# A change to a kernel

A Trainium2 kernel in Tile for eight cores. Each change is traced through the code before it is run; then its result is given, and at the end why.

## The inputs

From the reference program:

~~~python
kernel_name = 'mk_conv_attn_hybrid_d2_conv_nchw256_r4_57004c'
~~~

The reference program's inputs, by name, type and shape, before any split over the cores:

~~~text
x: bfloat16 [8, 64, 56, 56]
L0_conv_weight: bfloat16 [64, 576]
L1_attn_Wq: bfloat16 [64, 64]
L1_attn_bq: bfloat16 [64]
L1_attn_Wk: bfloat16 [64, 64]
L1_attn_bk: bfloat16 [64]
L1_attn_Wv: bfloat16 [64, 64]
L1_attn_bv: bfloat16 [64]
L1_ffn_gate_w: bfloat16 [64, 16]
L1_ffn_gate_b: bfloat16 [16]
L1_ffn_w1: bfloat16 [16, 64, 128]
L1_ffn_w2: bfloat16 [16, 64, 128]
L1_ffn_w3: bfloat16 [16, 128, 64]
~~~

## The kernel

This version passes the check below.

~~~python
import numpy as np
import concourse.bass as bass
from concourse import mybir
BF = mybir.dt.bfloat16
F32 = mybir.dt.float32
FH = mybir.dt.float16
I32 = mybir.dt.int32
U16 = mybir.dt.uint16
AF = mybir.ActivationFunctionType
ALU = mybir.AluOpType
AX = mybir.AxisListType
HW = 3136
NB = 7
QB = 448
NK = 25
TT_ = 112
E = 16
def input_shard_spec():
    return {"x": (("core_a", "core_b", "hbm"), None, None, None)}
def bc(ap, dim, n):
    u = ap.unsqueeze(dim)
    s = list(u.shape)
    s[dim] = n
    return u.broadcast_to(s)
def kernel(tc, ins, outs):
    nc = tc.nc
    V, S, G, P, Y = nc.vector, nc.scalar, nc.gpsimd, nc.tensor, nc.sync
    x = ins["x"][0].rearrange("c h w -> c (h w)")
    out = outs[0]
    ident_np = np.eye(128, dtype=np.float32)
    cent_np = np.zeros((128, 64), np.float32)
    cent_np[:64] = np.eye(64) - 1.0 / 64
    g4_np = np.zeros((128, 128), np.float32)
    for p in range(128):
        for m in range(128):
            if p // 4 == (m % 64) // 2:
                g4_np[p, m] = 0.25
    cf_np = np.concatenate([ident_np, g4_np], axis=1)
    cb_np = np.concatenate([ident_np, cent_np], axis=1)
    st_np = np.zeros((128, 64), np.float32)
    st_np[:64], st_np[64:] = np.eye(64), np.eye(64)
    cb_np = np.concatenate([cb_np, st_np], axis=1)
    cf_d = nc.inline_tensor(cf_np, name="cf_const")
    cb_d = nc.inline_tensor(cb_np, name="cb_const")
    ch_np, CH = consts16()
    ch_d = nc.inline_tensor(ch_np, name="ch_const")
    cr_np = np.zeros((128, 135), np.float32)
    for p in range(112):
        cr_np[p, p % 16:128:16] = 1
        cr_np[p, 128 + p // 16] = 1
    cr_d = nc.inline_tensor(cr_np, name="cr_const")
    from contextlib import ExitStack
    with ExitStack() as st:
        cst = st.enter_context(tc.sbuf_pool(name="cst", bufs=1))
        big = st.enter_context(tc.sbuf_pool(name="big", bufs=1))
        wk = st.enter_context(tc.sbuf_pool(name="wk", bufs=2))
        pS = st.enter_context(tc.psum_pool(name="ps_s", bufs=2))
        pU = st.enter_context(tc.psum_pool(name="ps_u", bufs=1))
        pM = st.enter_context(tc.psum_pool(name="ps_m", bufs=1))
        turn, spare = [0], [False]
        def bank(name):
            turn[0] = (turn[0] + 1) % (4 if spare[0] else 3)
            if turn[0] == 3:
                return pU.tile([128, 512], F32, name=name, tag="U")
            return pM.tile([128, 512], F32, name=name, tag="m%d" % turn[0])
        def bank2(name):
            return pS.tile([128, 2, 512], F32, name=name, tag="sp")
        pst = ExitStack()
        pro = pst.enter_context(tc.sbuf_pool(name="pro", bufs=1))
        x128 = pro.tile([128, 1568], BF, name="x128")
        Y.dma_start(out=x128[:], in_=x.rearrange("c (t f) -> (c t) f", t=2))
        xr = big.tile([128, HW], BF, name="xr")
        cf = cst.tile([128, 256], F32, name="cf")
        G.dma_start(out=cf[:], in_=cf_d[:, :])
        cb = cst.tile([128, 256], BF, name="cb")
        G.dma_start(out=cb[:], in_=cb_d[:, :])
        cw = cst.tile([64, 576], BF, name="cw")
        S.dma_start(out=cw[:], in_=ins["L0_conv_weight"][:, :])
        identf, g4 = cf[:, 0:128], cf[:, 128:256]
        ident, cent = cb[:, 0:128], cb[0:64, 128:192]
        stk = cb[:, 192:256]
        qkv = cst.tile([64, 3, 64], BF, name="qkv")
        for i, n in enumerate(("Wq", "Wk", "Wv")):
            Y.dma_start(out=qkv[:, i, :], in_=ins["L1_attn_" + n][:, :])
        bqv = cst.tile([64, 1], BF, name="bqv")
        Y.dma_start(out=bqv[:], in_=ins["L1_attn_bq"][:].unsqueeze(1))
        S.dma_start(out=xr[0:64, :], in_=x)
        Y.dma_start(out=xr[64:128, :], in_=x)
        warm = cst.tile([128, 512], BF, name="warm")
        V.memset(warm[:], 0.0)
        onesf = cst.tile([128, 1], F32, name="onesf")
        G.memset(onesf[:], 1.0)
        eps5 = cst.tile([128, 1], F32, name="eps5")
        G.memset(eps5[:], 1e-5)
        sq0 = cst.tile([128, 1], F32, name="sq0")
        S.activation(sq0[:], eps5[:], AF.Sqrt)
        xp = pro.tile([128, 58, 58], FH, name="xp")
        G.memset(xp[0:64, 0, :], 0.0)
        G.memset(xp[0:64, 57, :], 0.0)
        G.memset(xp[64:128, 56:58, :], 0.0)
        G.memset(xp[:, :, 0:1], 0.0)
        G.memset(xp[:, :, 57:58], 0.0)
        tT = big.tile([64, HW], FH, name="tT")
        xaug = big.tile([128, NK, 64], FH, name="xaug")
        G.memset(xaug[:, :, 63:64], 1.0)
        kT = big.tile([128, HW], FH, name="kT")
        qT = big.tile([128, HW], FH, name="qT")
        lq = cst.tile([64, 2, 64], FH, name="lq")
        waug = cst.tile([128, 65], F32, name="waug")
        G.memset(waug[:], 0.0)
        ch = cst.tile([128, ch_np.shape[1]], FH, name="ch")
        cr = cst.tile([128, 135], F32, name="cr")
        gw = cst.tile([128, E], BF, name="gw")
        gb = cst.tile([128, E], BF, name="gb")
        wpad = cst.tile([128, 2, E, 256], BF, name="wpad")
        w3d = cst.tile([128, E, 2, 64], BF, name="w3d")
        K = {n: ch[0:p_, o_:o_ + w_] for n, (p_, o_, w_) in CH.items()}
        PEe = mybir.EngineType.PE
        ms = ExitStack()
        ms.enter_context(tc.manual_schedule(engines={PEe, mybir.EngineType.Activation}))
        def heat(n, rhs):
            for _ in range(n):
                P.matmul(wb[:], warm[:, 0:128], rhs, start=True, stop=True)
        bst = cst.tile([128, 4, 6], F32, name="bst")
        for i in range(4):
            V.bn_stats(bst[:, i, :], x128[:, i * 392:(i + 1) * 392])
        mv = cst.tile([128, 2], F32, name="mv")
        V.bn_aggr(mv[:], bst[:].rearrange("p a b -> p (a b)"))
        V.scalar_tensor_tensor(mv[:, 1:2], mv[:, 0:1], mv[:, 0:1], mv[:, 1:2], op0=ALU.mult, op1=ALU.add)
        wb = bank("warm")
        heat(8, warm[:])
        cps = bank("cps")[:].bitcast(BF).rearrange("p (k o) -> p k o", o=64)
        cwv = cw[:].rearrange("o (c t) -> o c t", t=9)
        for kw in range(3):
            P.transpose(cps[0:64, kw, :], cwv[:, :, kw], ident[0:64, 0:64])
            P.transpose(cps[0:64, 3 + kw, :], cwv[:, :, 6 + kw], ident[0:64, 0:64])
            P.transpose(cps[64:128, kw, :], cwv[:, :, 3 + kw], ident[0:64, 0:64])
        gps = bank("gps")
        P.matmul(gps[:, 0:2], g4, mv[:], start=True, stop=True)
        gs = cst.tile([128, 2], F32, name="gs")
        V.tensor_copy(gs[:], gps[:, 0:2])
        gv = cst.tile([128, 4], F32, name="gv")
        V.scalar_tensor_tensor(gv[:, 0:1], gs[:, 0:1], gs[:, 0:1], gs[:, 1:2], op0=ALU.mult, op1=ALU.subtract)
        S.activation(gv[:, 1:2], gv[:, 0:1], AF.Sqrt, bias=eps5[:], scale=-1.0)
        V.reciprocal(gv[:, 2:3], gv[:, 1:2])
        V.scalar_tensor_tensor(gv[:, 3:4], gs[:, 0:1], -1.0, gv[:, 2:3], op0=ALU.mult, op1=ALU.mult)
        cwt = cst.tile([128, 6, 64], BF, name="cwt")
        V.tensor_copy(cwt[0:64, :, :], cps[0:64, 0:6, :])
        V.tensor_copy(cwt[64:128, 0:3, :], cps[64:128, 0:3, :])
        heat(7, xr[:, 0:512])
        xr3 = xr[:].rearrange("p (h w) -> p h w", h=56)
        cuts = [0, 17, 33, 49, 56]
        for s_ in range(4):
            lo, hi = cuts[s_], cuts[s_ + 1]
            V.tensor_scalar(xp[0:64, 1 + lo:1 + hi, 1:57], xr3[0:64, lo:hi], gv[0:64, 2:3], gv[0:64, 3:4], op0=ALU.mult, op1=ALU.add)
            if s_ < 2:
                S.activation(xp[64:128, lo:hi, 1:57], xr3[64:128, lo:hi], AF.Identity, scale=gv[64:128, 2:3], bias=gv[64:128, 3:4])
            else:
                V.tensor_scalar(xp[64:128, lo:hi, 1:57], xr3[64:128, lo:hi], gv[64:128, 2:3], gv[64:128, 3:4], op0=ALU.mult, op1=ALU.add)
        wqa = cst.tile([64, 64], F32, name="wqa")
        wka = cst.tile([64, 64], F32, name="wka")
        wva = cst.tile([64, 64], F32, name="wva")
        for dst, i in ((wqa, 0), (wka, 1), (wva, 2)):
            G.tensor_tensor(dst[:], qkv[:, i, :], qkv[:, i, 63:64].broadcast_to([64, 64]), op=ALU.subtract)
        G.tensor_copy(wqa[:, 63:64], bqv[:])
        wp = pU.tile([128, 512], F32, name="wp", tag="U")
        gm = [cst.tile([64, 64], F32, name=f"gm{i}") for i in range(4)]
        bnd = cst.tile([64, 2], F32, name="bnd")
        g4s = cst.tile([64, 64], F32, name="g4s")
        cv = cst.tile([64, 1], F32, name="cv")
        fl = cst.tile([1, 4], F32, name="fl")
        fli = cst.tile([1, 1], I32, name="fli")
        def bound():
            P.matmul(wp[0:64, 0:64], wqa[:], wka[:], start=True, stop=True)
            P.matmul(wp[0:64, 64:128], qkv[:, 0, :], qkv[:, 1, :], start=True, stop=True)
            P.matmul(wp[0:64, 320:321], qkv[:, 1, :], bqv[:], start=True, stop=True)
            V.tensor_scalar(lq[:], bc(wp[0:64, 0:64], 1, 2), 0.125, None, op0=ALU.mult)
            V.tensor_scalar(gm[0][:], wp[0:64, 64:128], 0.125, None, op0=ALU.mult)
            yield
            for i in range(3):
                P.matmul(wp[0:64, 128 + 64 * i:192 + 64 * i], gm[i][:], gm[i][:], start=True, stop=True)
                V.tensor_copy(gm[i + 1][:], wp[0:64, 128 + 64 * i:192 + 64 * i])
                yield
            V.tensor_tensor(g4s[:], gm[3][:], gm[3][:], op=ALU.mult)
            V.tensor_reduce(bnd[:, 0:1], g4s[:], axis=AX.X, op=ALU.add)
            V.tensor_scalar(cv[:], wp[0:64, 320:321], 0.125, None, op0=ALU.mult)
            V.tensor_tensor(bnd[:, 1:2], cv[:], cv[:], op=ALU.mult)
            yield
            P.matmul(wp[0:1, 322:324], onesf[0:64, :], bnd[:], start=True, stop=True)
            V.tensor_scalar(fl[:, 0:1], wp[0:1, 322:323], 0.0281, None, op0=ALU.is_le)
            V.tensor_scalar(fl[:, 1:2], wp[0:1, 323:324], 5.2, None, op0=ALU.is_le)
            V.tensor_tensor(fl[:, 2:3], fl[:, 0:1], fl[:, 1:2], op=ALU.mult)
            V.tensor_copy(fli[:], fl[:, 2:3])
            yield
            for g in range(2):
                P.matmul(wp[g * 64:(g + 1) * 64, 324:388], wva[:], identf[0:64, 0:64], start=True, stop=True)
            V.tensor_copy(waug[0:63, 0:64], wp[0:63, 324:388])
            V.tensor_copy(waug[64:127, 0:64], wp[64:127, 324:388])
            for g in (63, 127):
                G.dma_start(out=waug[g:g + 1, 0:64], in_=ins["L1_attn_bv"][:].unsqueeze(0))
                Y.dma_start(out=waug[g:g + 1, 64:65], in_=cf[0:1, 0:1])
        bnd_ = bound()
        ngs = [2, 2, 2, 1]
        kks = [[(7 * s_ + i, 128 if 7 * s_ + i < 24 else 64) for i in range(7 if s_ < 3 else 4)] for s_ in range(4)]
        cpt, xct, kpt, vst = {}, {}, {}, {}
        def conv(s_):
            cp = cpt[s_] = bank("cp")
            for k in range(6):
                for g in range(ngs[s_]):
                    b = 2 * s_ + g
                    o = cp[g * 64:(g + 1) * 64, 0:QB]
                    if k < 3:
                        P.matmul(o, cwt[:, k, :], xp[:, 8 * b:8 * b + 8, k:k + 56], start=(k == 0), stop=False)
                    else:
                        P.matmul(o, cwt[0:64, k, :], xp[0:64, 8 * b + 2:8 * b + 10, k - 3:k - 3 + 56], start=False, stop=(k == 5))
            for g in range(ngs[s_]):
                b = 2 * s_ + g
                if g == 0:
                    V.tensor_copy(tT[:, b * QB:(b + 1) * QB], cp[0:64, 0:QB])
                else:
                    S.copy(tT[:, b * QB:(b + 1) * QB], cp[64:128, 0:QB])
        def center(s_):
            xct[s_] = bank("xc")[:, 0:QB].rearrange("p (i c) -> p i c", c=64)
            for i, (k, m) in enumerate(kks[s_]):
                P.matmul(xct[s_][0:m, i, :], xr[0:64, k * 128:k * 128 + m], cent, start=True, stop=False)
                P.matmul(xct[s_][0:m, i, :], tT[:, k * 128:k * 128 + m], cent, start=False, stop=True)
        def spans(s_):
            return [(0, 7, 128)] if s_ < 3 else [(0, 3, 128), (3, 4, 64)]
        def norm_a(s_):
            vst[s_] = wk.tile([128, 3, 7], F32, name="vs")
            sq = wk.tile([128, 7, 64], F32, name="sq")
            for i0, i1, m in spans(s_):
                S.activation(sq[0:m, i0:i1, :], xct[s_][0:m, i0:i1, :], AF.Square)
                V.tensor_reduce(vst[s_][0:m, 0, i0:i1], sq[0:m, i0:i1, :], axis=AX.X, op=ALU.add)
        def norm_b(s_):
            vs = vst[s_]
            for i0, i1, m in spans(s_):
                S.activation(vs[0:m, 1, i0:i1], vs[0:m, 0, i0:i1], AF.Sqrt, bias=eps5[0:m, :], scale=1.0 / 64)
                V.reciprocal(vs[0:m, 2, i0:i1], vs[0:m, 1, i0:i1])
                V.tensor_tensor(xaug[0:m, 7 * s_ + i0:7 * s_ + i1, 0:63], xct[s_][0:m, i0:i1, 0:63],
                                bc(vs[0:m, 2, i0:i1], 2, 63), op=ALU.mult)
        def keys(s_):
            kp = bank2("kp")
            for i, (k, m) in enumerate(kks[s_]):
                for g in range(2):
                    P.matmul(kp[g * 64:(g + 1) * 64, i // 4, (i % 4) * 128:(i % 4) * 128 + m], xaug[0:m, k, :], ident[0:m, 0:m], start=True, stop=True)
            c0 = 896 * s_
            c1 = 512 if s_ < 3 else QB
            V.tensor_copy(kT[:, c0:c0 + c1], kp[:, 0, 0:c1])
            if s_ < 3:
                S.copy(kT[:, c0 + 512:c0 + 896], kp[:, 1, 0:384])
        def query(s_):
            qp = bank2("qp")
            for g in range(ngs[s_]):
                b = 2 * s_ + g
                P.matmul(qp[:, g, 0:QB], lq[:].rearrange('c t d -> c (t d)'), kT[0:64, b * QB:(b + 1) * QB], start=True, stop=True)
                if g == 0:
                    S.copy(qT[:, b * QB:(b + 1) * QB], qp[:, g, 0:QB])
                else:
                    V.tensor_copy(qT[:, b * QB:(b + 1) * QB], qp[:, g, 0:QB])
        def loads():
            G.memset(wpad[64:128, 0, :, :], 0.0)
            wz = G.memset(wpad[0:64, 1, :, :], 0.0)
            with tc.issue_after(getattr(wz, "ins", wz)):
                G.dma_start(out=ch[:], in_=ch_d[:, :])
                G.dma_start(out=cr[:], in_=cr_d[:, :])
            V.tensor_copy(wpad[0:64, 0, 0, 0:256:128], gv[0:64, 2:4])
            V.tensor_copy(wpad[64:128, 1, 0, 0:256:128], gv[64:128, 2:4])
            V.tensor_copy(w3d[:, 0, :, 0], gv[:, 2:4])
            Y.dma_start(out=gw[0:64, :], in_=ins["L1_ffn_gate_w"][:, :])
            Y.dma_start(out=gw[64:128, :], in_=ins["L1_ffn_gate_w"][:, :])
            Y.dma_start(out=gb[:], in_=ins["L1_ffn_gate_b"][:].partition_broadcast(128))
            for g in range(2):
                for j, n in enumerate(("w1", "w2")):
                    Y.dma_start(out=wpad[g * 64:(g + 1) * 64, g, :, j * 128:(j + 1) * 128],
                                in_=ins["L1_ffn_" + n][:, :, :].rearrange("e c h -> c e h"))
            for g in range(2):
                Y.dma_start(out=w3d[:, :, g, :], in_=ins["L1_ffn_w3"][:, :, :].rearrange("e h o -> h e o"))
        nx = lambda: next(bnd_, None)
        conv(0); nx()
        conv(1); nx()
        center(0); norm_a(0); norm_b(0); loads()
        conv(2); nx()
        center(1); norm_a(1); nx()
        keys(0); norm_b(1)
        query(0)
        center(2); norm_a(2); nx()
        conv(3)
        keys(1); norm_b(2)
        query(1); nx()
        center(3); norm_a(3)
        keys(2); norm_b(3)
        S.activation(sq0[0:64, :], vst[3][0:64, 1, 3:4], AF.Exp)
        query(2); nx()
        keys(3)
        query(3)
        safe = nc.values_load(fli[0:1, 0:1], min_val=0, max_val=1)
        ms.close()
        def row_max(k0, m):
            qs = lambda p1: qT[0:p1, bass.ds(k0, m)]
            mx = wk.tile([128, NB], F32, name="mx")
            for b in range(NB):
                rp = bank("rp")[:, 0:QB]
                P.matmul(rp[0:m], qs(64), kT[0:64, b * QB:(b + 1) * QB], start=True, stop=True)
                V.tensor_reduce(mx[0:m, b:b + 1], rp[0:m], axis=AX.X, op=ALU.max)
            nm = wk.tile([128, 128], FH, name="nm")
            V.memset(nm[:], 0.0)
            for c in (63, 127):
                V.tensor_reduce(nm[0:m, c:c + 1], mx[0:m, :], axis=AX.X, op=ALU.max, negate=True)
            rq = bank("rq")
            P.matmul(rq[:, 0:m], nm[0:m, :], ident[0:m, 0:m], start=True, stop=True)
            V.tensor_tensor(qs(128), qs(128), rq[:, 0:m], op=ALU.add)
        with tc.If(safe == 0):
            with tc.For_i(0, 24, 1) as k_:
                row_max(k_ * 128, 128)
            row_max(24 * 128, 64)
        pst.close()
        oall = big.tile([64, HW], BF, name="oall")
        with tc.sbuf_pool(name="ex", bufs=7) as exp_pool, tc.sbuf_pool(name="sbp", bufs=2) as sbp:
            queue, att, live = [], [True], []
            def tick():
                for g in list(queue):
                    try:
                        next(g)
                    except StopIteration:
                        queue.remove(g)
            units = [(b, k) for b in range(NB) for k in range(13)]
            U_, ub_ = {}, {}
            pend = []
            def scores(b, kp_):
                n = 2 if kp_ < 12 else 1
                m = 128 if kp_ < 12 else 64
                sp = bank2("sp")
                for a in range(n):
                    k = 2 * kp_ + a
                    P.matmul(sp[0:m, a, 0:QB], kT[a * 64:(a + 1) * 64, k * 128:k * 128 + m],
                             qT[a * 64:(a + 1) * 64, b * QB:(b + 1) * QB], start=True, stop=True)
                return sp
            def expo(kp_, sp):
                n = 2 if kp_ < 12 else 1
                m = 128 if kp_ < 12 else 64
                pe = exp_pool.tile([128, 2, QB], BF, name="pe")
                S.activation(pe[0:m, 0:n, :], sp[0:m, 0:n, 0:QB], AF.Exp)
                return pe
            def av(b, kp_, pe):
                if kp_ == 0:
                    U_[b] = pU.tile([128, 512], F32, name="U", tag="U")
                n = 2 if kp_ < 12 else 1
                m = 128 if kp_ < 12 else 64
                for a in range(n):
                    k = 2 * kp_ + a
                    P.matmul(U_[b][a * 64:(a + 1) * 64, 0:QB], xaug[0:m, k, :], pe[0:m, a, :],
                             start=(k < 2), stop=(k >= 23))
                if kp_ == 12:
                    ub_[b] = wk.tile([128, QB], F32, name="ub")
                    V.tensor_copy(ub_[b][:], U_[b][:, 0:QB])
                    done(b)
            def post(b, sb, off):
                ub = ub_[b]
                for _ in range(2):
                    yield
                ob = bank("O")
                O = ob[0:TT_, 0:260].rearrange("p (i d) -> p i d", i=4)
                for i in range(4):
                    P.matmul(O[:, i, :], ub[:, i * TT_:(i + 1) * TT_], waug[:], start=True, stop=True)
                tkb = bank("tk")
                for i in range(4):
                    k = 4 * b + i
                    P.matmul(tkb[0:TT_, i * 64:(i + 1) * 64], xr[0:64, k * TT_:(k + 1) * TT_], ident[0:64, 0:64], start=True, stop=False)
                    P.matmul(tkb[0:TT_, i * 64:(i + 1) * 64], tT[:, k * TT_:(k + 1) * TT_], ident[0:64, 0:64], start=False, stop=True)
                rd = wk.tile([TT_, 4], F32, name="rd")
                V.reciprocal(rd[:], O[:, :, 64])
                t2 = wk.tile([TT_, 4, 64], F32, name="t2", bufs=3)
                V.tensor_tensor(t2[:], O[:, :, 0:64], bc(rd[:], 2, 64), op=ALU.mult)
                V.tensor_tensor(t2[:], t2[:], tkb[0:TT_, 0:256].rearrange("p (i c) -> p i c", c=64), op=ALU.add)
                G.tensor_copy(sb["t2b"][:, off:off + 4, :], t2[:])
                st6 = wk.tile([TT_, 4, 6], F32, name="st6")
                mv2 = wk.tile([TT_, 4, 2], F32, name="mv2")
                for i in range(4):
                    V.bn_stats(st6[:, i, :], t2[:, i, :])
                for i in range(4):
                    V.bn_aggr(mv2[:, i, :], st6[:, i, :])
                rs = rsqrt(V, G, wk, mv2[:, :, 1], 1e-5, TT_, 4)
                xf = wk.tile([TT_, 4, 64], F32, name="xf")
                xn = wk.tile([TT_, 4, 2, 64], FH, name="xn")
                for i in range(4):
                    V.tensor_scalar(xf[:, i, :], t2[:, i, :], mv2[:, i, 0:1], rs[:, i:i + 1], op0=ALU.subtract, op1=ALU.mult)
                G.tensor_copy(xn[:, :, 0, :], xf[:])
                G.tensor_tensor(xn[:, :, 1, :], xf[:], xn[:, :, 0, :], op=ALU.subtract)
                for _ in range(7):
                    yield
                xtp = bank("xtp")
                for i in range(4):
                    for g in range(2):
                        P.matmul(xtp[g * 64:(g + 1) * 64, i * TT_:(i + 1) * TT_], xn[:, i, 0, :], ident[0:TT_, 0:TT_], start=True, stop=True)
                V.tensor_copy(sb["xT"][:, off * TT_:(off + 4) * TT_], xtp[:, 0:QB])
                xlp = bank("xlp")
                for i in range(4):
                    P.matmul(xlp[:, i * TT_:(i + 1) * TT_], xn[:, i, :, :].rearrange("p a c -> p (a c)"), ident[0:TT_, 0:TT_], start=True, stop=True)
                for _ in range(2):
                    yield
                xTl = wk.tile([128, QB], FH, name="xTl")
                S.copy(xTl[:], xlp[:, 0:QB])
                for _ in range(2):
                    yield
                lb = bank("lp")
                lp = lb[0:TT_, 0:64].rearrange("p (i e) -> p i e", i=4)
                for i in range(4):
                    P.matmul(lp[:, i, :], xTl[:, i * TT_:(i + 1) * TT_], gw[:], start=True, stop=True)
                lg = wk.tile([TT_, 4, E], F32, name="lg")
                V.tensor_tensor(lg[:], lp, bc(gb[0:TT_, :], 1, 4), op=ALU.add)
                for i in range(4):
                    V.max(sb["m8"][:, off + i, :], lg[:, i, :])
                for i in range(4):
                    V.max_index(sb["mi"][:, off + i, :], sb["m8"][:, off + i, :], lg[:, i, :])
                sb["posts"] += 1
            def experts(sb, nt, q0):
                while sb["posts"] < sb["nb"] or sum(live) > 1:
                    yield
                live.append(1)
                yield
                nch = sb["nch"]
                hc = nch // 2
                fcol = sb["fcol"]
                rcol = sb["rcol"]
                t = lambda nm, sh, dt_=F32: sbp.tile(sh, dt_, name=nm)
                ef = t("ef", [TT_, 2, nt])
                V.tensor_copy(ef[:], sb["mi"][:, :, 0:2].rearrange("p i r -> p r i"))
                dl = t("dl", [TT_, 2, nt])
                V.tensor_tensor(dl[:, 0, :], sb["m8"][:, :, 1], sb["m8"][:, :, 0], op=ALU.subtract)
                oh = t("oh", [TT_, 2, nt, E], FH)
                io16 = K["io64"][0:TT_, 0:E].unsqueeze(1).unsqueeze(1).broadcast_to([TT_, 2, nt, E])
                V.tensor_tensor(oh[:], io16, bc(ef[:], 3, E), op=ALU.is_equal)
                m12 = t("m12", [TT_, nt, E], FH)
                V.tensor_tensor(m12[:], oh[:, 0], oh[:, 1], op=ALU.add)
                for _ in range(3):
                    yield
                S.activation(dl[:, 1, :], dl[:, 0, :], AF.Tanh, scale=0.5)
                d16 = t("d16", [TT_, 2, nt], FH)
                V.tensor_scalar(d16[:, 0, :], dl[:, 1, :], -0.25, 0.25, op0=ALU.mult, op1=ALU.add)
                V.tensor_scalar(d16[:, 1, :], dl[:, 1, :], 0.25, 0.25, op0=ALU.mult, op1=ALU.add)
                cb_ = bank("cnt")
                for i in range(nt):
                    P.matmul(cb_[0:E, 0:1], m12[:, i, :], K["ones"][0:TT_, 0:1], start=(i == 0), stop=(i == nt - 1))
                ct = t("ct", [E, 1])
                V.tensor_copy(ct[:], cb_[0:E, 0:1])
                cc_ = t("cc_", [E, 14])
                V.tensor_scalar(cc_[:], K["th"][0:E, 0:14], ct[:, 0:1], None, op0=ALU.is_lt)
                ce = t("ce", [E, 2])
                V.tensor_reduce(ce[:, 0:1], cc_[:], axis=AX.X, op=ALU.add)
                ceb = t("ceb", [E, 128], FH)
                V.tensor_scalar(ceb[:], K["ones"][0:E, :], ce[:, 0:1], None, op0=ALU.mult)
                for _ in range(2):
                    yield
                rb = bank("rank")
                rp = rb[0:TT_, 0:nt * E]
                m12f = m12[:].rearrange("p i e -> p (i e)")
                P.matmul(rp, K["tri"], m12f, start=True, stop=False, skip_group_check=True)
                for d_ in range(1, nt):
                    P.matmul(rb[0:TT_, d_ * E:nt * E], K["ones"][0:TT_, 0:TT_], m12f[:, 0:(nt - d_) * E], start=False, stop=False, skip_group_check=True)
                P.matmul(rp, ceb[:, 0:TT_], K["su64"][:, 0:nt * E], start=False, stop=True, skip_group_check=True)
                ib = bank("incl")
                P.matmul(ib[0:E, 0:1], K["ui"], ceb[:, 0:1], start=True, stop=True)
                V.tensor_copy(ce[:, 1:2], ib[0:E, 0:1])
                gm_ = t("gm_", [E, 48], FH)
                V.tensor_scalar(gm_[:, 0:nch], K["io64"][0:E, 0:nch], ce[:, 1:2], None, op0=ALU.is_ge)
                tm = t("tm", [TT_, 2, nt, E])
                V.tensor_tensor(tm[:], oh[:], bc(rp.rearrange("p (i e) -> p i e", i=nt), 1, 2), op=ALU.mult)
                pos = t("pos", [TT_, 2, nt])
                V.tensor_reduce(pos[:], tm[:], axis=AX.X, op=ALU.add)
                for _ in range(4):
                    yield
                ib = bank("cnum")
                P.matmul(ib[0:1, 64:64 + nch], K["ones"][0:E, 0:1], gm_[:, 0:nch], start=True, stop=True, skip_group_check=True)
                eid = t("eid", [1, 48], I32)
                V.tensor_scalar(eid[:, 0:nch], ib[0:1, 64:64 + nch], 15.0, 0.0, op0=ALU.min, op1=ALU.max)
                pi = t("pi", [TT_, 3, 2 * nt], I32)
                V.tensor_copy(pi[:, 0, :], pos[:].rearrange("p r i -> p (r i)"))
                V.tensor_scalar(pi[:, 1, :], pi[:, 0, :], 63, None, op0=ALU.bitwise_and)
                V.tensor_scalar(pi[:, 2, :], pi[:, 0, :], 6, None, op0=ALU.arith_shift_right)
                pf = t("pf", [TT_, 2, 2 * nt])
                V.tensor_copy(pf[:], pi[:, 1:3, :])
                ne = 2 * nt
                A = t("A", [TT_, ne, 64], FH)
                for r in range(2):
                    V.tensor_tensor(A[:, r * nt:(r + 1) * nt, :], bc(K["io64"][0:TT_, :], 1, nt), bc(pf[:, 0, r * nt:(r + 1) * nt], 2, 64), op=ALU.is_equal)
                B = t("B", [TT_, ne, 48], FH)
                V.tensor_tensor(B[:, :, 0:nch], bc(K["io64"][0:TT_, 0:nch], 1, ne), bc(pf[:, 1, :], 2, nch), op=ALU.is_equal)
                tk = K["tok"][0:TT_, 0:nt].unsqueeze(1).unsqueeze(3).broadcast_to([TT_, 2, nt, nch])
                G.tensor_tensor(B[:, :, 0:nch].rearrange("p (r i) n -> p r i n", r=2), B[:, :, 0:nch].rearrange("p (r i) n -> p r i n", r=2), tk, op=ALU.mult)
                R = t("R", [TT_, 2, nt, 7])
                V.tensor_tensor(R[:], bc(pos[:], 3, 7), cr[0:TT_, 128:135].unsqueeze(1).unsqueeze(1).broadcast_to([TT_, 2, nt, 7]), op=ALU.mult)
                for _ in range(7):
                    yield
                tb = bank("tokp")
                for j in range(ne):
                    P.matmul(tb[0:64, 0:nch], A[:, j, :], B[:, j, 0:nch], start=(j == 0), stop=(j == ne - 1))
                tks = t("tks", [64, 48], FH)
                V.memset(tks[:, nch:48], 0.0)
                V.tensor_copy(tks[:, 0:nch], tb[0:64, 0:nch])
                for _ in range(2):
                    yield
                fb = bank("fidx")
                fv = fb[:, 0:192].rearrange("p (n a) -> p a n", a=4)
                for a in range(4):
                    P.matmul(fv[:, a, :], K["rep"][:, a * 128:(a + 1) * 128], tks[:], start=True, stop=True)
                fi = t("fi", [128, fcol], U16)
                V.tensor_copy(fi[0:64, :], fb[0:64, 0:fcol])
                V.tensor_copy(fi[64:128, :], fb[64:128, hc * 4:hc * 4 + fcol])
                rbk = bank("ridx")
                P.matmul(rbk[:, 0:ne * 7], cr[0:TT_, 0:128], R[:].rearrange("p r i c -> p (r i c)"), start=True, stop=True)
                ri = t("ri", [128, rcol], U16)
                V.memset(ri[:, nt * 7:rcol], 0)
                V.tensor_copy(ri[0:64, 0:nt * 7], rbk[0:64, 0:nt * 7])
                V.tensor_copy(ri[64:128, 0:nt * 7], rbk[64:128, nt * 7:ne * 7])
                xg = t("xg", [128, fcol * 16], BF)
                for c in range(0, fcol, 60):
                    w = min(60, fcol - c)
                    G.indirect_copy(xg[:, c * 16:(c + w) * 16], sb["xT"][:, :], fi[:, c:c + w], i_know_this_is_slow=True)
                db = bank("dTp")
                P.matmul(db[0:ne, 0:TT_], d16[:].rearrange("p r i -> p (r i)"), ident[0:TT_, 0:TT_], start=True, stop=True)
                dT = t("dT", [ne, TT_], FH)
                V.tensor_copy(dT[:], db[0:ne, 0:TT_])
                for _ in range(6):
                    yield
                ys = t("ys", [128, nch * 64], BF)
                def up(c0, n):
                    if att[0]:
                        hb = bank("h")
                        hv = hb[:].rearrange("p (a n) -> p a n", a=2)
                    else:
                        hv = bank2("h")
                    for c in range(c0, c0 + n):
                        if (c - c0) % 4 == 0:
                            m = min(4, c0 + n - c)
                            _, ev = nc.values_load_multi_w_load_instructions(
                                eid[0:1, c:c + m], engines=[PEe], min_val=0, max_val=15,
                                skip_runtime_bounds_check_because="clamped to [0, 15] by the vector engine when it is written")
                            evs.extend(ev)
                        j = c - c0
                        x0 = (c % hc) * 64
                        for a in range(2):
                            P.matmul(hv[:, a, j * 64:(j + 1) * 64],
                                     wpad[:, c // hc, bass.ds(evs[c], 1), a * 128:(a + 1) * 128].rearrange("p e h -> p (e h)"),
                                     xg[:, x0:x0 + 64], start=True, stop=True)
                        if j % 2 == 1:
                            yield
                    hd.append((hv, c0, n, att[0]))
                def mid():
                    hv, c0, n, tanh = hd.pop(0)
                    w = n * 64
                    h_ = wk.tile([128, 512], BF, name="h_", bufs=5)
                    th = wk.tile([128, 512], BF, name="th")
                    if tanh:
                        S.activation(th[:, 0:w], hv[:, 0, 0:w], AF.Tanh, scale=0.5)
                        u = wk.tile([128, 256], BF, name="u")
                        V.scalar_tensor_tensor(u[:, 0:w], th[:, 0:w], 1.0, hv[:, 0, 0:w], op0=ALU.add, op1=ALU.mult)
                        V.tensor_tensor(h_[:, 0:w], u[:, 0:w], hv[:, 1, 0:w], op=ALU.mult)
                    else:
                        S.activation(th[:, 0:w], hv[:, 0, 0:w], AF.Silu)
                        V.scalar_tensor_tensor(h_[:, 0:w], th[:, 0:w], 2.0, hv[:, 1, 0:w], op0=ALU.mult, op1=ALU.mult)
                    md.append((h_, c0, n))
                def down():
                    yb = bank("yb")
                    first, tot = md[0][1], 0
                    while md and tot + md[0][2] <= 8:
                        h_, c0, n = md.pop(0)
                        for j in range(n):
                            P.matmul(yb[:, tot * 64:(tot + 1) * 64], w3d[:, bass.ds(evs[c0 + j], 1), :, :].rearrange("p e a o -> p (e a o)"),
                                     h_[:, j * 64:(j + 1) * 64], start=True, stop=True)
                            tot += 1
                    if att[0]:
                        V.tensor_copy(ys[:, first * 64:(first + tot) * 64], yb[:, 0:tot * 64])
                    else:
                        S.copy(ys[:, first * 64:(first + tot) * 64], yb[:, 0:tot * 64])
                hd, md, evs = [], [], []
                c0 = 0
                while c0 < nch or hd or md:
                    if md and (sum(m_[2] for m_ in md) > 8 or len(md) > 2 or c0 >= nch and not hd):
                        down()
                    if hd:
                        mid()
                    if c0 < nch:
                        n = min(4 if att[0] else 8, nch - c0)
                        yield from up(c0, n)
                        c0 += n
                    else:
                        yield
                        yield
                yr = t("yr", [128, rcol * 16], BF)
                G.indirect_copy(yr[:], ys[:], ri[:], i_know_this_is_slow=True)
                for _ in range(4):
                    yield
                for h in range(nt // 4):
                    dbb = bank("dB")
                    for i in range(4):
                        k = 4 * h + i
                        P.matmul(dbb[:, i * TT_:(i + 1) * TT_], K["sel%d" % nt][:, k * 128:(k + 1) * 128], dT[:], start=True, stop=True)
                    yd = wk.tile([128, QB], BF, name="yd")
                    V.tensor_tensor(yd[:], yr[:, h * QB:(h + 1) * QB], dbb[:, 0:QB], op=ALU.mult)
                    yield
                    yield
                    fo = bank("fo")
                    P.matmul(fo[0:64, 0:QB], stk, yd[:], start=True, stop=False, skip_group_check=True)
                    for i in range(4):
                        P.matmul(fo[0:64, i * TT_:(i + 1) * TT_], sb["t2b"][:, 4 * h + i, :], ident[0:TT_, 0:TT_], start=False, stop=(i == 3), skip_group_check=True)
                    V.tensor_copy(oall[:, q0 + h * QB:q0 + (h + 1) * QB], fo[0:64, 0:QB])
                    yield
                live.pop()
            sbs, plan = {}, [(0, 1), (1, 2), (3, 2), (5, 1), (6, 1)]
            for b0, nb in plan:
                nt = 4 * nb
                N = nt * TT_
                nch = (2 * N + 16 * 63) // 64
                nch += nch % 2
                sb = dict(nch=nch, fcol=-(-nch * 2 // 3) * 3, rcol=-(-nt * 7 // 3) * 3, nt=nt, b0=b0, nb=nb, posts=0, last=b0 + nb - 1,
                          t2b=sbp.tile([TT_, nt, 64], BF, name="t2b", bufs=4), xT=sbp.tile([128, N], BF, name="xT", bufs=4),
                          m8=sbp.tile([TT_, nt, 8], F32, name="m8", bufs=4), mi=sbp.tile([TT_, nt, 8], mybir.dt.uint32, name="mi", bufs=4))
                for b in range(b0, b0 + nb):
                    sbs[b] = sb
            def pend_av():
                n = 0
                while pend and n < 4 and (n == 0 or pend[0][0] == b0_):
                    b0_ = pend[0][0]
                    av(*pend.pop(0))
                    n += 1
            def done(b):
                sb = sbs[b]
                queue.append(post(b, sb, 4 * (b - sb["b0"])))
                if b == sb["last"]:
                    queue.append(experts(sb, sb["nt"], sb["b0"] * QB))
            with tc.manual_schedule(engines={PEe, mybir.EngineType.Activation}):
                for i in range(0, len(units), 2):
                    cur = [(b, k, scores(b, k)) for b, k in units[i:i + 2]]
                    cur = [(b, k, expo(k, sp)) for b, k, sp in cur]
                    tick()
                    pend_av()
                    pend.extend(cur)
                    tick()
                while pend:
                    pend_av()
                att[0] = False
                spare[0] = True
                while queue:
                    tick()
        every = big.tile([64, 8, HW], BF, name="every")
        with tc.collective(replica_groups=[list(range(8))], shared_outs=[every[:]], sems=1) as cc:
            (recv,) = cc.sems
            cc.remote_dma_broadcast_einops(every[:], oall[:], remote_sem=recv, repeat="R p f -> S p R f")
            cc.wait_inc(recv, 16, acquire=[every[:]])
        ov = out[:, :, :, :].rearrange("b c h w -> c b (h w)")
        Y.dma_start(out=ov[:, 0:4, :], in_=every[:, 0:4, :])
        S.dma_start(out=ov[:, 4:8, :], in_=every[:, 4:8, :])
def consts16():
    parts, table, col = [], {}, 0
    def add(name, arr):
        nonlocal col
        full = np.zeros((128, arr.shape[1]), np.float32)
        full[:arr.shape[0]] = arr
        parts.append(full)
        table[name] = (arr.shape[0], col, arr.shape[1])
        col += arr.shape[1]
    k, m = np.arange(112)[:, None], np.arange(112)[None]
    add("tri", (k < m).astype(np.float32))
    add("ones", np.ones((128, 128), np.float32))
    k, m = np.arange(16)[:, None], np.arange(16)[None]
    add("ui", (k <= m).astype(np.float32))
    add("su64", np.tile(64.0 * (k < m), (1, 8)))
    rep = np.zeros((64, 4, 128), np.float32)
    for a in range(4):
        for q in range(128):
            rep[16 * a + q % 16, a, q] = 1
    add("rep", rep.reshape(64, 512))
    add("io64", np.tile(np.arange(64, dtype=np.float32), (128, 1)))
    add("tok", np.arange(112)[:, None] + 112.0 * np.arange(8)[None])
    add("th", np.tile(64.0 * np.arange(14), (128, 1)))
    for nt in (4, 8):
        sel = np.zeros((2 * nt, nt, 128), np.float32)
        for r in range(2):
            for i in range(nt):
                sel[r * nt + i, i, r * 64:(r + 1) * 64] = 1
        add("sel%d" % nt, sel.reshape(2 * nt, nt * 128))
    return np.concatenate(parts, axis=1), table
def rsqrt(V, G, pool, var, eps, p, n):
    v = pool.tile([p, n], F32, name="rs_v")
    V.tensor_scalar(v[:], var, eps, None, op0=ALU.add)
    hi = pool.tile([p, n], I32, name="rs_i")
    V.tensor_scalar(hi[:], v[:].bitcast(I32), 1, None, op0=ALU.arith_shift_right)
    y = pool.tile([p, n], F32, name="rs_y")
    V.tensor_scalar(y[:].bitcast(I32), hi[:], -1.0, float(0x5F3759DF), op0=ALU.mult, op1=ALU.add)
    w = pool.tile([p, n], F32, name="rs_w")
    G.tensor_scalar(w[:], v[:], -0.5, None, op0=ALU.mult)
    a = pool.tile([p, n], F32, name="rs_a")
    for _ in range(2):
        V.tensor_tensor(a[:], y[:], y[:], op=ALU.mult)
        V.tensor_tensor(a[:], a[:], w[:], op=ALU.mult)
        V.scalar_tensor_tensor(y[:], a[:], 1.5, y[:], op0=ALU.add, op1=ALU.mult)
    return y
~~~

## The check

Each version is built for the chip and then run in the instruction-level simulator with its race detector on. The run must end, and the outputs must be finite and agree with the reference within bounds. A version can fail by a data race, a semaphore race, a deadlock, NaN or inf, wrong values, a read of memory that it has not written, or a refusal by the build. The simulator fills memory that was never written with NaN and refuses most reads of bytes that still belong to an earlier tile. Tile gives a tile its slot at its first write; tiles of one tag take their slots in the order in which the code first writes them, while other ready work may be reordered; a deadlock over slots is found when the kernel is built.

## Change 1, to the kernel above

~~~diff
--- before.py
+++ after.py
@@ -374,20 +374,23 @@
                 V.tensor_tensor(t2[:], O[:, :, 0:64], bc(rd[:], 2, 64), op=ALU.mult)
                 V.tensor_tensor(t2[:], t2[:], tkb[0:TT_, 0:256].rearrange("p (i c) -> p i c", c=64), op=ALU.add)
                 G.tensor_copy(sb["t2b"][:, off:off + 4, :], t2[:])
+                yield
                 st6 = wk.tile([TT_, 4, 6], F32, name="st6")
                 mv2 = wk.tile([TT_, 4, 2], F32, name="mv2")
                 for i in range(4):
                     V.bn_stats(st6[:, i, :], t2[:, i, :])
                 for i in range(4):
                     V.bn_aggr(mv2[:, i, :], st6[:, i, :])
+                yield
                 rs = rsqrt(V, G, wk, mv2[:, :, 1], 1e-5, TT_, 4)
+                yield
                 xf = wk.tile([TT_, 4, 64], F32, name="xf")
                 xn = wk.tile([TT_, 4, 2, 64], FH, name="xn")
-                for i in range(4):
-                    V.tensor_scalar(xf[:, i, :], t2[:, i, :], mv2[:, i, 0:1], rs[:, i:i + 1], op0=ALU.subtract, op1=ALU.mult)
+                V.tensor_tensor(xf[:], t2[:], bc(mv2[:, :, 0], 2, 64), op=ALU.subtract)
+                G.tensor_tensor(xf[:], xf[:], bc(rs[:], 2, 64), op=ALU.mult)
                 G.tensor_copy(xn[:, :, 0, :], xf[:])
                 G.tensor_tensor(xn[:, :, 1, :], xf[:], xn[:, :, 0, :], op=ALU.subtract)
-                for _ in range(7):
+                for _ in range(4):
                     yield
                 xtp = bank("xtp")
                 for i in range(4):
@@ -397,8 +400,7 @@
                 xlp = bank("xlp")
                 for i in range(4):
                     P.matmul(xlp[:, i * TT_:(i + 1) * TT_], xn[:, i, :, :].rearrange("p a c -> p (a c)"), ident[0:TT_, 0:TT_], start=True, stop=True)
-                for _ in range(2):
-                    yield
+                yield
                 xTl = wk.tile([128, QB], FH, name="xTl")
                 S.copy(xTl[:], xlp[:, 0:QB])
                 for _ in range(2):
@@ -409,8 +411,10 @@
                     P.matmul(lp[:, i, :], xTl[:, i * TT_:(i + 1) * TT_], gw[:], start=True, stop=True)
                 lg = wk.tile([TT_, 4, E], F32, name="lg")
                 V.tensor_tensor(lg[:], lp, bc(gb[0:TT_, :], 1, 4), op=ALU.add)
+                yield
                 for i in range(4):
                     V.max(sb["m8"][:, off + i, :], lg[:, i, :])
+                yield
                 for i in range(4):
                     V.max_index(sb["mi"][:, off + i, :], sb["m8"][:, off + i, :], lg[:, i, :])
                 sb["posts"] += 1
@@ -433,7 +437,7 @@
                 V.tensor_tensor(oh[:], io16, bc(ef[:], 3, E), op=ALU.is_equal)
                 m12 = t("m12", [TT_, nt, E], FH)
                 V.tensor_tensor(m12[:], oh[:, 0], oh[:, 1], op=ALU.add)
-                for _ in range(3):
+                for _ in range(2):
                     yield
                 S.activation(dl[:, 1, :], dl[:, 0, :], AF.Tanh, scale=0.5)
                 d16 = t("d16", [TT_, 2, nt], FH)
@@ -442,6 +446,7 @@
                 cb_ = bank("cnt")
                 for i in range(nt):
                     P.matmul(cb_[0:E, 0:1], m12[:, i, :], K["ones"][0:TT_, 0:1], start=(i == 0), stop=(i == nt - 1))
+                yield
                 ct = t("ct", [E, 1])
                 V.tensor_copy(ct[:], cb_[0:E, 0:1])
                 cc_ = t("cc_", [E, 14])
@@ -464,12 +469,12 @@
                 V.tensor_copy(ce[:, 1:2], ib[0:E, 0:1])
                 gm_ = t("gm_", [E, 48], FH)
                 V.tensor_scalar(gm_[:, 0:nch], K["io64"][0:E, 0:nch], ce[:, 1:2], None, op0=ALU.is_ge)
+                yield
                 tm = t("tm", [TT_, 2, nt, E])
                 V.tensor_tensor(tm[:], oh[:], bc(rp.rearrange("p (i e) -> p i e", i=nt), 1, 2), op=ALU.mult)
                 pos = t("pos", [TT_, 2, nt])
                 V.tensor_reduce(pos[:], tm[:], axis=AX.X, op=ALU.add)
-                for _ in range(4):
-                    yield
+                yield
                 ib = bank("cnum")
                 P.matmul(ib[0:1, 64:64 + nch], K["ones"][0:E, 0:1], gm_[:, 0:nch], start=True, stop=True, skip_group_check=True)
                 eid = t("eid", [1, 48], I32)
@@ -481,16 +486,20 @@
                 pf = t("pf", [TT_, 2, 2 * nt])
                 V.tensor_copy(pf[:], pi[:, 1:3, :])
                 ne = 2 * nt
+                yield
                 A = t("A", [TT_, ne, 64], FH)
                 for r in range(2):
+                    if r:
+                        yield
                     V.tensor_tensor(A[:, r * nt:(r + 1) * nt, :], bc(K["io64"][0:TT_, :], 1, nt), bc(pf[:, 0, r * nt:(r + 1) * nt], 2, 64), op=ALU.is_equal)
+                yield
                 B = t("B", [TT_, ne, 48], FH)
                 V.tensor_tensor(B[:, :, 0:nch], bc(K["io64"][0:TT_, 0:nch], 1, ne), bc(pf[:, 1, :], 2, nch), op=ALU.is_equal)
                 tk = K["tok"][0:TT_, 0:nt].unsqueeze(1).unsqueeze(3).broadcast_to([TT_, 2, nt, nch])
                 G.tensor_tensor(B[:, :, 0:nch].rearrange("p (r i) n -> p r i n", r=2), B[:, :, 0:nch].rearrange("p (r i) n -> p r i n", r=2), tk, op=ALU.mult)
                 R = t("R", [TT_, 2, nt, 7])
                 V.tensor_tensor(R[:], bc(pos[:], 3, 7), cr[0:TT_, 128:135].unsqueeze(1).unsqueeze(1).broadcast_to([TT_, 2, nt, 7]), op=ALU.mult)
-                for _ in range(7):
+                for _ in range(4):
                     yield
                 tb = bank("tokp")
                 for j in range(ne):
~~~

### Trace

1. The diff, in order.
 - post, after `t2b`: three new yields split bn_stats/aggr, `rsqrt` and `xf`. `xf` becomes a V subtract and a G multiply (wk, SBUF). The 7 yields become 4.
 - post: `xlp` to `S.copy(xTl` goes from 2 yields to 1. New yields stand after `lg` and after `V.max`.
 - experts: 3 yields become 2, with one after the `cnt` matmuls, one between `gm_` and `tm` (which reads bank `rank`), and 4 become 1 before `cnum`.
 - experts: yields around `A`; 7 become 4 before `tokp`.

2. New operands. `bc(mv2[:, :, 0], 2, 64)` is [112,4,64], the shape of `t2`; `bc(rs[:], 2, 64)` likewise. The G multiply reads and writes SBUF only, in fp32, the same sequence of operations as the fused form. `mv2` and `rs` are written before their reads. This closes.

3. What do moved yields govern? PSUM banks. `bank` rotates `turn[0]` through three tags (m1, m2, m0) with bufs=1 while `spare[0]` is False, so the third allocation after a tile takes that tile's bank. PE and Activation are under `manual_schedule`, so they run in code order. A PE write to a reused bank waits for every access of the earlier tile. That is harmless if the remaining reader is on V (`ct`, `tm`): those need only earlier matmuls. It is dangerous where the remaining access is a later PE matmul, or an S instruction behind an `expo` whose `scores` come later on PE.

4. Such a tile is `h` in `up`: allocated at tick T with two chunks, two more at T+1, and read at T+2 by `S.activation(th[:, 0:w], hv[:, 0, 0:w], AF.Tanh`. So interleaving has to be counted.

5. Tick numbering: iteration i runs scores, expo, tick 2i, `pend_av`, tick 2i+1. Last units are 12, 25, 38, 51 for b = 0..3, popped at iterations 7, 13, 20, 26 (a pair straddling two b pops only the first). So the posts first step at ticks 15, 27, 41, 53.

6. New post offsets: O/tk at 2, bn at 3, rsqrt at 4, xf at 5, `xtp` and `xlp` at 9, `S.copy` at 10, `lp` at 12, max at 13, max_index and `posts += 1` at 14. Before: `xtp`/`xlp` 9, copy 11, `lp` and posts 13.

7. New experts offsets from E0 (`live.append`): `cnt` 3, `rank`/`incl` 6, `tm` 7, `cnum` 8, A 9 and 10, B 11, `tokp` 15, `fidx`/`ridx`/`dTp` 17, first `up` 23. Before: cnt 4, rank 6, cnum 10, tokp 17, fidx 19, up 25.

8. Experts 0 (X0): post 0 ends at 15+14 = 29, and X0 follows it in the queue, so E0 = 29. The first `up` is at 52. nch is 30, in groups of 4, two ticks each: `h` at 52, 54, 56, 58, 60, 62, 64, 66. `down` runs first at 60 and 64, when `md` holds 12 chunks.

9. Experts 1 (X1): post 1 ends at 41, post 2 at 41+14 = 55. `sum(live)` is 1, so E0 = 55: cnt 58, rank/incl 61, tm 62, cnum 63. Post 3: O/tk at 55, xtp/xlp at 62, copy at 63, lp at 65. Queue order is X0, post 2, X1, post 3.

10. Is a bank taken three allocations after an `h` before its Tanh?
 - h at 52: `lp` of post 2 at 53, one.
 - h at 54: O, tk at 55, two.
 - h at 56: none by the end of 57.
 - h at 58: `cnt`, one; then `yb` at 60 is the second, ahead of `mid`.
 - h at 60: `rank`, `incl` at 61, two.
 - h at 62: at 62 post 3, behind X0, takes `xtp`, `xlp`, two. At 63 X0 writes its second half, then X1 runs `ib = bank("cnum")`: the third. It takes the bank of h(62).

11. Follow that. The `cnum` matmul must wait until h(62) is released, which needs its Tanh at tick 64. Between ticks 63 and 64 stands iteration 32: `scores` on PE, then `expo` on S. PE order: cnum, scores(32). S order: expo(32), then Tanh of h(62). Thus cnum waits for Tanh, Tanh stands behind expo(32), expo(32) needs scores(32), and scores(32) stands behind cnum. That is a closed cycle.

12. Could another slot or order open it? `pM` has bufs=1, `spare[0]` is set only after the attention loop, and both engines keep code order. `bank2` is used by `up` only when `att[0]` is False. No exit.

13. Does the same count convict the earlier code? There X0's E0 = 28, `up` begins at 53 and h falls on odd ticks. X1's E0 = 54, with rank/incl at 60 and cnum at 64. h(61) is followed by xtp, xlp at 62, two, and read at 63; h(63) by cnum at 64, one. No third allocation, so it agrees with passing.

14. `xlp` to `S.copy`, quickly: post 1 has 36 to 37 with one bank (`cnum` of X0 at 37) between; post 2 has 50 to 51 with none. These are safe. The `cnt` and `rank` holds have V readers and close by step 3.

15. Forecast: arithmetic and addressing hold, but the retimed yields bring `cnum` of the second expert group onto the bank of a live `h`, a cycle through PE and Activation order that does not depend on schedule. A slot deadlock is expected when the kernel is built.

Verdict before the run: it deadlocks (chance of passing: 5 in 100).

### Result

The version deadlocked.

~~~text
concourse.bass_interp.DeadlockException: Deadlock detected!
Tile ri_2605 (needed by I-2606, InstMemset from kernel.py::522) is waiting for a slot of tag 'ri' (without tag= or offset=, a tile's tag is its name) of pool 'sbp' (bufs=2); all of that tag's slots are held by ri_1236, ri_1917.
Tile tks_3053 (needed by I-3054, InstMemset from kernel.py::508) is waiting for a slot of tag 'tks' (without tag= or offset=, a tile's tag is its name) of pool 'sbp' (bufs=2); all of that tag's slots are held by tks_1863, tks_2554.
Tile cnum_1664 (needed by I-1665, InstMatmult from kernel.py::479) is waiting for a slot of tag 'm2' of pool 'ps_m' (bufs=1); all of that tag's slots are held by h_1623.
If the tiles on a line above must be live at the same time, raise bufs= for their tag or give some of them another tag.
Core 0, ins I-1667, InstTensorScalarPtr from kernel.py::481 deadlocked waiting for instruction I-1665, InstMatmult from kernel.py::479 to complete in instruction I-1667
Core 0, ins I-1677, InstMatmult from kernel.py::336 deadlocked waiting for instruction I-1665, InstMatmult from kernel.py::479 to start in instruction I-1677
Core 0, ins I-1679, InstMatmult from kernel.py::336 deadlocked waiting for instruction I-1677, InstMatmult from kernel.py::336 to start in instruction I-1679
Core 0, ins I-1680, InstMatmult from kernel.py::336 deadlocked waiting for instruction I-1677, InstMatmult from kernel.py::336 to start in instruction I-1680
Core 0, ins I-1682, InstActivation from kernel.py::343 deadlocked waiting for instruction I-1677, InstMatmult from kernel.py::336 to complete in instruction I-1682
Core 0, ins I-1684, InstActivation from kernel.py::343 deadlocked waiting for instruction I-1680, InstMatmult from kernel.py::336 to complete in instruction I-1684
Core 0, ins I-1684, InstActivation from kernel.py::343 deadlocked waiting for instruction I-1682, InstActivation from kernel.py::343 to start in instruction I-1684
[cut]
~~~

## Trying a fix

Step 11 found it: `cnum_1664` is X1's `cnum` at tick 63, and `h_1623`, holding `m2`, is X0's h(62). I-1677 and I-1682 are the following `scores` and `expo`. The `ri` and `tks` lines likely follow from that stall. One more yield before `cnum` suffices.

~~~diff
--- before.py
+++ after.py
@@ -476,4 +476,5 @@
                 V.tensor_reduce(pos[:], tm[:], axis=AX.X, op=ALU.add)
                 yield
+                yield
                 ib = bank("cnum")
                 P.matmul(ib[0:1, 64:64 + nch], K["ones"][0:E, 0:1], gm_[:, 0:nch], start=True, stop=True, skip_group_check=True)
~~~

X0's `h` falls on ticks 53 to 67, X1's from 79; X1's `cnum` moves to 64. A full `h` finishes on an even tick and meets its Tanh on the next odd one, with no `expo` between. At 62 and 88 `xtp` is a third allocation, but follows the second half of `h`, so Tanh can proceed. h(67) sees only `yb`. After the loop four banks rotate. The remaining risk is a miscounted tick. Chance of passing: 86 in 100.

The patched version passed the check.

The run confirms that the yield before `cnum` removes the cycle for the check; it did not print the forecast ticks, and the patched version was not run on a chip. The price is one tick of the change's shortening: `cnum` stands at offset 9, against 10 before the change and 8 in it. The rotation is as before, so the cure rests on timing; making `bank` pass over the tag of an `h` until `mid` has read it is another possible mend.

## Why change 1 failed

The rule, from the code and the message: under a fixed engine order, a rotating single-slot tag must not return to a tile that the blocked engine has still to access, or whose last reader waits behind later work of that engine. Before the change, X1's `cnum` at tick 64 was the first allocation after the `h` of tick 63. Each full `h` finished on an even tick, with its Tanh on the next odd one and no `expo` between.

On a chip. The build stops while the instructions are being ordered, so no program exists and nothing reaches a chip.

The trace in hindsight. The forecast of a deadlock was right. Step 11 decided it, after steps 5 to 10 placed `cnum` at tick 63 as the third bank after the `h` of tick 62; those counts recompute.

Step 13 is false in "No third allocation": in the passing kernel the `h` of tick 59 is followed by `rank` and `incl` at 60 and `yb` at 61, the third, since `down()` precedes `mid()`. What protects it is that its Tanh follows in the same step, before any later scores. For the `h` of tick 63 the step's count of one is short as well: after `cnum` at 64, `yb` at 65 also precedes its Tanh, which makes two and still not a third.

The "two ticks each" of step 8 does not hold for the last group of X0: it has two chunks and takes one tick, so the `h` of 66 meets its Tanh at 67. The cycle does not turn on it.

By the code, the patched version meets a third allocation too, `xtp` at 62 after the `h` of 61. It passed because the second half of that `h` is already issued and its Tanh at 63 has no new `expo` in front. So the number of allocations alone does not decide; what stands between the third one and the Tanh does.

To carry over. When yields move in generators that share a rotating set of single-slot PSUM tags under a fixed engine order, count the allocations between each tile's first write and its last access. For any that reaches the rotation length, check whether an access still to come is on the blocked engine itself, or is queued behind work that needs the blocked engine.
